# A change to a kernel

A Trainium2 kernel in raw Bass. Each change is traced through the code before it is run; then its result is given, and at the end why.

## The inputs

From the reference program:

~~~python
kernel_name = 'mk_xattn_ffn_d1_seqx_r8_9e6e47'
~~~

The reference program's inputs, by name, type and shape:

~~~text
x: float32 [16, 128, 256]
fside_S2_0: float32 [128]
ctx_2048: float32 [16, 128, 256]
L0_xattn_k: float32 [16, 256]
L0_ffn_Wg: float32 [16, 256]
L0_ffn_W1: float32 [16, 176, 256]
L0_ffn_W3: float32 [16, 176, 256]
L0_ffn_W2: float32 [16, 256, 176]
L0_ffn_Ws1: float32 [352, 256]
L0_ffn_Ws3: float32 [352, 256]
L0_ffn_Ws2: float32 [256, 352]
~~~

## The kernel

This version passes the check below. Parts that the changes do not touch are left out, as marked.

~~~python
from contextlib import ExitStack
import numpy as np
import concourse.bass as bass
from concourse import mybir
ALU = mybir.AluOpType
ACT = mybir.ActivationFunctionType
AX_X = mybir.AxisListType.X
F32 = mybir.dt.float32
BF16 = mybir.dt.bfloat16
I32 = mybir.dt.int32
U32 = mybir.dt.uint32
P = 128
B, D, L = 16, 128, 256
H, C = 16, 8
HH = H // 2
UNITS = B * D // P
LB = L // P
KV = HH * P
EPS = 1e-5
E, TOPK, G = 16, 4, 4
GE = E // G
TOP_G = 2
INTER = 176
HI = INTER // 2
NSH = 2
TOK = B * D
REGION = TOK + P
TILES = TOK * TOPK // P + E
ROW = L + 2 * E
SW = NSH * INTER
CHUNKS = tuple((c, min(P, SW - c)) for c in range(0, SW, P))
GT = 4
GROUPS = UNITS // GT
TB = GT
BATCHES = UNITS // TB
ROUTE0 = 6
KEEP_WARM = 16
WARM_UP = 40
LATE = 4
DEPTH = 4
LIVE = TILES - 1
RINGED = 64
LAST = LIVE - RINGED
PARTS = UNITS // 2
SOON = 4
def build(nc, x_d, ctx_d, ctxt_d, ctxr_d, toep_d, bias_d, wg_d, w13_d, w2_d, ws13_d, ws2_d, out_d):
    rows_d = nc.dram_tensor("rows_scratch", ((E + 1) * REGION, ROW), F32, kind="Internal").ap()
    y_d = nc.dram_tensor("y_scratch", (TOPK * TOK + 2 * E * P, L), F32, kind="Internal").ap()
    with ExitStack() as ctx:
        def sb(name, shape, dt=F32):
            return ctx.enter_context(nc.sbuf_tensor(name, shape, dt))
        def sem(name):
            return ctx.enter_context(nc.semaphore(name))
        heads_ps = [ctx.enter_context(nc.psum_tensor(f"heads{i}", [P, 1024], F32)) for i in range(2)]
        bank = [heads_ps[i // 2][:, i % 2 * 512:(i % 2 + 1) * 512] for i in range(4)]
        bank += [ctx.enter_context(nc.psum_tensor(f"bank{i}", [P, 512], F32)) for i in range(4, 8)]
        w13 = sb("w13", [P, E, LB, 2 * INTER])
        ws13 = sb("ws13", [P, LB, 2, SW])
        ws2 = sb("ws2", [P, len(CHUNKS), L])
        w2 = sb("w2", [HI, E, 2, L])
        wg = sb("wg", [P, LB, E])
        toep = sb("toep", [P, H, L])
        ctx_rep = sb("ctx_rep", [P, 2, HH, L])
        kv = sb("kv", [P, 2, LB, KV])
        prod = sb("prod", [P, 2, HH // 2, L])
        ctx_n = sb("ctx_n", [P, 2, L])
        ctx_tr = sb("ctx_tr", [P, 2, LB, P])
        v = sb("v", [P, 2, L])
        vc = sb("vc", [P, 2, L])
        skip = sb("skip", [P, 2, L])
        spread = sb("spread", [P, L])
        resid = sb("resid", [P, UNITS, L])
        rows = sb("rows", [P, UNITS, ROW])
        xn_tr_all = sb("xn_tr_all", [P, UNITS, LB, P])
        logits = sb("logits", [P, UNITS, E])
        ln1 = sb("ln1", [P, UNITS, 8])
        ln2 = sb("ln2", [P, UNITS, 8])
        eps = sb("eps", [P, 1])
        neg_half = sb("neg_half", [P, 1])
        ident = sb("ident", [P, P])
        sum_i = sb("sum_i", [P, 2, 32])
        blocks = sb("blocks", [P, P])
        skip_w = sb("skip_w", [P, 2, P])
        bias_c = sb("bias_c", [P, 2])
        before = sb("before", [P, P], BF16)
# ... lines 86 to 103 left out
        NE = TB * E
        SMALL = 192
        ROUTING = 18 * NE + SMALL
# ... lines 107 to 111 left out
        def carve(n):
            cut[0] += n
            return tf[:, cut[0] - n:cut[0]]
        xg = [carve(ROW) for _ in range(DEPTH)]
        x_tr = [carve(L).rearrange("p (b n) -> p b n", b=LB) for _ in range(2)]
        act1 = [carve(INTER) for _ in range(2)]
        hid = [carve(INTER) for _ in range(2)]
# ... lines 119 to 128 left out
        def parts(*mems):
            return [mem[:, at:at + 2 * L].rearrange("p (u l) -> p u l", u=2)
                    for mem, n in mems for at in range(0, n * 2 * L, 2 * L)]
        slot_parts = [parts((wide_rep, PARTS)), parts((xn_tr_all[:].rearrange("p u b n -> p (u b n)"), PARTS)),
                      parts((kv_flat, PARTS)),
                      parts((prod[:].rearrange("p g h l -> p (g h l)"), 4), (ws13[:].rearrange("p b w n -> p (b w n)"), 2),
                            (ctx_n[:].rearrange("p q l -> p (q l)"), 1), (ctx_tr[:].rearrange("p q b n -> p (q b n)"), 1))]
        y_ps = [mem[:, :].rearrange("p (h l) -> p h l", l=L) for mem in heads_ps]
        o_ps = bank[4][:, 0:L]
        g_ps = bank[5][:, 0:L]
        tr_ps = bank[6][:, 0:L].rearrange("p (b n) -> p b n", b=LB)
        xn_ps = bank[7][:, 0:L].rearrange("p (b n) -> p b n", b=LB)
        logit_ps = bank[7][:, 256:256 + E]
        rank_ps = [bank[i][:, at:at + NE].rearrange("p (t e) -> p t e", e=E) for i, at in
                   ((5, 256), (5, 256), (6, 0), (6, NE))]
        count_ps = bank[6][:, 256:256 + UNITS * E].rearrange("p (t e) -> p t e", e=E)
        up_ps = [bank[i][:, 0:2 * INTER] for i in (0, 1)]
        ht_ps = [bank[i][0:HI, 0:2 * P].rearrange("p (b n) -> p b n", b=2) for i in (2, 3)]
        dn_ps = [bank[i][:, 0:L] for i in (4, 5)]
        xt_ps = [bank[i][:, 0:L].rearrange("p (b n) -> p b n", b=LB) for i in (6, 7)]
        wait_taken = sem("wait_taken")
        toep_in = [sem(f"toep_in{n}") for n in range(4)]
        bias_in, wg_in, wsh_in, w_in = sem("bias_in"), sem("wg_in"), sem("wsh_in"), sem("w_in")
        x_in = [sem(f"x_in{n}") for n in range(5)]
        ctr_in, cn_in, cr_in = ([sem(f"{n}{q}") for q in range(2)] for n in ("ctx_tr_in", "ctx_n_in", "ctx_rep_in"))
        const = sem("const")
        skipw_ready, sums_ready = sem("skipw_ready"), sem("sums_ready")
        m1, q1, e1, p1, b1 = sem("mean1"), sem("square1"), sem("vareps1"), sem("rstd1"), sem("shift1")
        v_ready, vc_ready, vt_ps = sem("v_ready"), sem("vc_ready"), sem("vt_ps")
        kv_ready = sem("kv_ready")
        conv_done, prod_ready, even_done, sum_done = sem("conv_done"), sem("prod_ready"), sem("even_done"), sem("sum_done")
        g_done, skip_ready, xa_ready, resid_ready = sem("g_done"), sem("skip_ready"), sem("xa_ready"), sem("resid_ready")
        m2, q2, e2, p2, b2 = sem("mean2"), sem("square2"), sem("vareps2"), sem("rstd2"), sem("shift2")
        row_ready, xt_done, xnt_all = sem("row_ready"), sem("xt_done"), sem("xnt_all")
        logits_done, logits_ready = sem("logits_done"), sem("logits_ready")
        r = sem("route_step")
        counted, pad_ready = sem("counted"), sem("pad_ready")
        mx_sub, exp_done, sel_ready, rank_done, slots_ready, map_ready, placed = (
            sem("mx_sub"), sem("exp_done"), sem("sel_ready"), sem("rank_done"), sem("slots_ready"), sem("map_ready"), sem("placed"))
        scattered, padded = sem("scattered"), sem("padded")
        s_up, s_silu, s_hid, s_down = sem("shared_up"), sem("shared_silu"), sem("shared_hid"), sem("shared_down")
        rows_in = [sem(f"rows_in{b}") for b in range(DEPTH)]
        xtr_ps, xtr_ready, up_done, silu_done, hid_ready, ht_done, htr_ready, dn_done = (
            sem("xtr_ps"), sem("xtr_ready"), sem("up_done"), sem("silu_done"), sem("hid_ready"), sem("ht_done"),
            sem("htr_ready"), sem("dn_done"))
# ... lines 174 to 182 left out
        def v_forward(q):
            part = v[:, q, :]
            return bass.AP(part.tensor, part.offset + P - 1, [list(part.ap[0]), [P, LB], [-1, P]])
        def at_least(eng, s, n):
            if isinstance(n, int) and n <= 0:
                return
            eng.wait_ge(s, n)
        def part(eng):
            eng.sem_inc(wait_taken, 1)
# ... lines 192 to 197 left out
        def is_last(t):
            return isinstance(t, int) and t >= RINGED
        def multiplied(eng, n):
            if isinstance(n, int) and n > RINGED:
                eng.wait_ge(hid_last, n - RINGED)
            else:
                eng.wait_ge(hid_ready, n)
        def turned(eng, n):
            if isinstance(n, int) and n > RINGED:
                eng.wait_ge(htr_last, n - RINGED)
            else:
                eng.wait_ge(htr_ready, n)
        def has_own_rows(t):
            return isinstance(t, int) and t > RINGED
        C_IDENT, C_SUM, C_BLOCKS, C_ALL = 4, 5, 8, 19
        @block.sync
        def _(sp):
            def load_x(lo, hi, landed):
                sp.dma_start(resid[:, lo:hi, :], x_d[lo:hi].rearrange("u p l -> p u l")).then_inc(landed, 16)
            def load_tr(u):
                if u >= 2:
                    sp.wait_ge(kv_ready, u - 1)
                sp.dma_start(ctx_tr[:, u % 2, :, :].rearrange("p b n -> p (b n)"), ctxt_d[u]).then_inc(ctr_in[u % 2], 16)
            def load_n(u):
                if u >= 2:
                    sp.wait_ge(skip_ready, u - 1)
                    sp.wait_ge(vc_ready, u - 1)
                sp.dma_start(ctx_n[:, u % 2, :], ctx_d[u]).then_inc(cn_in[u % 2], 16)
            def load_rep(u):
                if u >= 2:
                    sp.wait_ge(prod_ready, (u - 1) * 2)
                sp.dma_start(ctx_rep[:, u % 2, :, :].rearrange("p h l -> p (h l)"), ctxr_d[u]).then_inc(cr_in[u % 2], 16)
# ... lines 230 to 234 left out
            def load_toep(q):
                for part in range(2):
                    h = q * HH + part * HH // 2
                    sp.dma_start(toep[:, h:h + HH // 2, :], toep_d[:, h:h + HH // 2, :]).then_inc(toep_in[2 * q + part], 16)
# ... lines 239 to 248 left out
            load_rep(1)
            sp.dma_start(wg[:], wg_d).then_inc(wg_in, 16)
            for u in range(2, UNITS):
                load_tr(u)
# ... lines 253 to 261 left out
            with sp.Fori(0, E - LATE) as e:
                load_expert(e, w_in)
            sp.wait_ge(slots_ready, BATCHES - 1)
            with sp.Fori(E - LATE, E) as e:
                load_expert(e, w_in)
# ... lines 267 to 280 left out
            def gather_last(j):
                at = sp.value_load(tile_row[0:1, bass.ds(j + RINGED, 1)], min_val=0, max_val=E * REGION)
                sp.dma_start(rows[:, bass.ds(j, 1), :].rearrange("p a r -> p (a r)"), rows_d[bass.ds(at, P)]
                             ).then_inc(last_in, 16)
# ... lines 285 to 309 left out
        def _(act):
            def moments(x, ln, u, m, sq, e):
                nc.scalar.activation(spread[:], x, ACT.Identity, scale=-1.0 / L, accum_out=ln[:, u, 0:1]).then_inc(m, 1)
                act.wait_ge(m, u + 1)
                nc.scalar.activation(spread[:], x, ACT.Square, bias=ln[:, u, 0:1], accum_out=ln[:, u, 1:2]
                                     ).then_inc(sq, 1)
                act.wait_ge(sq, u + 1)
                nc.scalar.activation(ln[:, u, 2:3], ln[:, u, 1:2], ACT.Identity, scale=1.0 / L, bias=eps[:]
                                     ).then_inc(e, 1)
            def moments1(u):
                act.wait_ge(x_in[0 if u < 2 else 1 if u < 4 else u // 4 + 1], 16)
                moments(resid[:, u, :], ln1, u, m1, q1, e1)
            def moments2(u):
                act.wait_ge(resid_ready, u + 1)
                moments(resid[:, u, :], ln2, u, m2, q2, e2)
            def shift1(u):
                act.wait_ge(p1, u + 1)
                nc.scalar.activation(ln1[:, u, 4:5], ln1[:, u, 0:1], ACT.Identity, scale=ln1[:, u, 3:4]).then_inc(b1, 1)
            def shift2(u):
                act.wait_ge(p2, u + 1)
                nc.scalar.activation(ln2[:, u, 4:5], ln2[:, u, 0:1], ACT.Identity, scale=ln2[:, u, 3:4]).then_inc(b2, 1)
            def norm1(u):
                act.wait_ge(b1, u + 1)
                if u >= 2:
                    act.wait_ge(vt_ps, u - 1)
                    act.wait_ge(vc_ready, u - 1)
                nc.scalar.activation(v_forward(u % 2), resid[:, u, :].rearrange("p (b n) -> p b n", b=LB), ACT.Identity,
                                     bias=ln1[:, u, 4:5], scale=ln1[:, u, 3:4]).then_inc(v_ready, 1)
            def norm2(u):
                act.wait_ge(b2, u + 1)
                nc.scalar.activation(rows[:, u, 0:L], resid[:, u, :], ACT.Identity,
                                     bias=ln2[:, u, 4:5], scale=ln2[:, u, 3:4]).then_inc(row_ready, 1)
            def copy_xn(u):
                act.wait_ge(xt_done, u + 1)
                nc.scalar.activation(xn_tr_all[:, u, :, :], xn_ps, ACT.Copy).then_inc(xnt_all, 1)
            def copy_logits(u):
                act.wait_ge(logits_done, u + 1)
                nc.scalar.activation(logits[:, u, :], logit_ps, ACT.Copy).then_inc(logits_ready, 1)
            def exponentials(b):
                act.wait_ge(mx_sub, b + 1)
                nc.scalar.activation(tmp[b][:, NE:2 * NE], tmp[b][:, 0:NE], ACT.Exp).then_inc(exp_done, 1)
            nc.scalar.preload_act_table(ACT.Identity)
            act.wait_ge(const, C_IDENT)
            for u in range(2):
                moments1(u)
                shift1(u)
                norm1(u)
            for u in range(UNITS):
                if u >= 2:
                    shift2(u - 2)
                    norm2(u - 2)
                if u >= 3:
                    copy_logits(u - 3)
                if u + 2 < UNITS:
                    moments1(u + 2)
                if u >= 2:
                    copy_xn(u - 2)
                if u >= 1:
                    moments2(u - 1)
                if u + 2 < UNITS:
                    shift1(u + 2)
                    norm1(u + 2)
                if u >= ROUTE0 and (u - ROUTE0) % TB == 0:
                    exponentials((u - ROUTE0) // TB)
            def src_tr(w, p):
                if not (isinstance(w, int) and w < 2):
                    act.wait_ge(up_done, w - 1)
                act.wait_ge(xtr_ps, w + 1)
                nc.scalar.activation(x_tr[p], xt_ps[p], ACT.Copy).then_inc(xtr_ready, 1)
            def silu(w, p):
                act.wait_ge(up_done, w + 1)
                if not (isinstance(w, int) and w < 2):
                    multiplied(act, w - 1)
                nc.scalar.activation(act1[p], up_ps[p][:, 0:INTER], ACT.Silu).then_inc(silu_done, 1)
            def store_y(t, p, b, before):
                act.wait_ge(dn_done, t + 1)
                at_least(act, y_sent[b], before * 16)
                nc.scalar.activation(y_sb[b], dn_ps[p], ACT.Copy).then_inc(y_ready, 1)
            def silu_shared(s):
                rows_c = CHUNKS[s % len(CHUNKS)][1]
                act.wait_ge(s_up, s + 1)
                if s >= 2:
                    act.wait_ge(s_hid, s - 1)
                nc.scalar.activation(act_s[s % 2][0:rows_c, :], bank[2 * (s % 2)][0:rows_c, :], ACT.Silu
                                     ).then_inc(s_silu, 1)
            act.wait_ge(sum_done, UNITS)
            shift2(UNITS - 2)
            norm2(UNITS - 2)
            copy_logits(UNITS - 3)
            moments2(UNITS - 1)
            silu_shared(0)
            shift2(UNITS - 1)
            norm2(UNITS - 1)
            copy_xn(UNITS - 2)
            silu_shared(1)
            copy_logits(UNITS - 2)
            copy_xn(UNITS - 1)
            silu_shared(2)
            copy_logits(UNITS - 1)
            exponentials(BATCHES - 1)
            nc.scalar.preload_act_table(ACT.Silu)
            for s in range(3, GROUPS * len(CHUNKS)):
                silu_shared(s)
            src_tr(0, 0)
            def routed_step(t, b, before):
                p = b % 2
                silu(t, p)
                src_tr(t + 1, 1 - p)
                if not (isinstance(t, int) and t < 2):
                    store_y(t - 2, p, (b - 2) % DEPTH, before if b >= 2 else before - 1)
            def copy_up(t, p):
                act.wait_ge(last_taken, t - RINGED + 1)
                nc.scalar.activation(up_sb[p], up_ps[p][:, INTER:], ACT.Identity, scale=picked_last[:, t - RINGED, 0:1]
                                     ).then_inc(up_copied, 1)
            def copy_h(w, p):
                act.wait_ge(ht_done, w + 1)
                act.wait_ge(dn_done, w - 1)
                nc.scalar.activation(hid_tr[p], ht_ps[p], ACT.Copy).then_inc(htr_last, 1)
            routed(act, routed_step)
            for t in range(RINGED, LIVE):
                p = t % 2
# ... lines 431 to 441 left out
        def _(pool):
            n = [0]
            def done(ins):
                n[0] += 1
                ins.then_inc(const, 1)
                pool.wait_ge(const, n[0])
# ... lines 448 to 459 left out
            def rstd1(u):
                pool.wait_ge(e1, u + 1)
                nc.gpsimd.tensor_tensor(ln1[:, u, 3:4], ln1[:, u, 2:3], neg_half[:], ALU.pow).then_inc(p1, 1)
            def rstd2(u):
                pool.wait_ge(e2, u + 1)
                nc.gpsimd.tensor_tensor(ln2[:, u, 3:4], ln2[:, u, 2:3], neg_half[:], ALU.pow).then_inc(p2, 1)
# ... lines 466 to 525 left out
            def send(t, b):
                pool.wait_ge(y_ready, t + 1)
                if is_last(t):
                    pool.wait_ge(last_dest, 1 if t < RINGED + SOON else 2)
                    dest = dest_last[:, t - RINGED:t - RINGED + 1]
                else:
# ... lines 532 to 553 left out
        def _(dve):
            def kv_blocks(u):
                dve.wait_ge(ctr_in[u % 2], 16 * (u // 2 + 1))
                dve.wait_ge(vt_ps, u + 1)
                if u >= 2:
                    dve.wait_ge(conv_done, 2 * (u - 1))
                nc.vector.tensor_tensor(
                    kv[:, u % 2, :, :].rearrange("p b (g i j) -> p (b g) i j", i=C, j=C),
                    tr_ps.rearrange("p b (g i) -> p (b g) i", i=C).unsqueeze(3).to_broadcast([P, LB * 2 * HH, C, C]),
                    ctx_tr[:, u % 2, :, :].rearrange("p b (g j) -> p (b g) j", j=C).unsqueeze(2)
                    .to_broadcast([P, LB * 2 * HH, C, C]), ALU.mult).then_inc(kv_ready, 1)
            def product(u, par):
                dve.wait_ge(conv_done, 2 * u + par + 1)
                if par == 0:
                    dve.wait_ge(cr_in[u % 2], 16 * (u // 2 + 1))
                if u >= 1:
                    dve.wait_ge(sum_done if par else even_done, u)
                nc.vector.tensor_tensor(prod[:, par, :, :], y_ps[par], ctx_rep[:, u % 2, par::2, :],
                                        ALU.mult).then_inc(prod_ready, 1)
            def add_x(u):
                dve.wait_ge(sum_done, u + 1)
                nc.vector.tensor_tensor(resid[:, u, :], o_ps, resid[:, u, :], ALU.add).then_inc(xa_ready, 1)
# ... lines 576 to 592 left out
            def then(ins):
                n[0] += 1
                ins.then_inc(r, 1)
                dve.wait_ge(r, n[0])
            def flat(b, i):
                return tmp[b][:, i * NE:(i + 1) * NE]
            def te(b, i):
                return flat(b, i).rearrange("p (t e) -> p t e", e=E)
            def tgg(b, i):
                return flat(b, i).rearrange("p (t g o) -> p t g o", g=G, o=G)
            def small(b, at, width):
                return tmp[b][:, 10 * NE + at:10 * NE + at + width]
            def onehot(b):
                return tmp[b][:, 10 * NE + SMALL:14 * NE + SMALL].rearrange("p (t k e) -> p t k e", t=TB, k=TOPK)
            def wide(b):
                return tmp[b][:, 14 * NE + SMALL:18 * NE + SMALL]
            def tiles_of(b):
                return slice(b * TB, (b + 1) * TB)
            def less_max(b):
                lg = logits[:, tiles_of(b), :]
                mx = small(b, 0, TB)
                dve.wait_ge(logits_ready, (b + 1) * TB)
                then(nc.vector.tensor_reduce(mx, lg, AX_X, ALU.max))
                nc.vector.tensor_tensor(te(b, 0), lg, mx.unsqueeze(2).to_broadcast([P, TB, E]),
                                        ALU.subtract).then_inc(mx_sub, 1)
            def scores(b):
                total, part_of = small(b, TB, TB), small(b, 2 * TB, TB)
                dve.wait_ge(exp_done, b + 1)
                then(nc.vector.tensor_reduce(total, te(b, 1), AX_X, ALU.add))
                then(nc.vector.reciprocal(part_of, total))
                then(nc.vector.tensor_tensor(te(b, 3), te(b, 1), part_of.unsqueeze(2).to_broadcast([P, TB, E]),
                                             ALU.mult))
            def groups(b):
                best = small(b, 32, TB * G)
                then(nc.vector.tensor_reduce(best, flat(b, 3).rearrange("p (n i) -> p n i", i=GE), AX_X, ALU.max))
                gm = best.rearrange("p (t g) -> p t g", g=G)
                other = gm.unsqueeze(2).to_broadcast([P, TB, G, G])
                own = gm.unsqueeze(3).to_broadcast([P, TB, G, G])
                then(nc.vector.tensor_tensor(tgg(b, 4), other, own, ALU.is_equal))
                then(nc.vector.tensor_tensor(tgg(b, 5), other, own, ALU.is_gt))
                dve.wait_ge(const, C_ALL)
                then(nc.vector.tensor_tensor(tgg(b, 4), tgg(b, 4), low[:].unsqueeze(1).to_broadcast([P, TB, G, G]),
                                             ALU.mult))
                then(nc.vector.tensor_tensor(tgg(b, 5), tgg(b, 4), tgg(b, 5), ALU.add))
            def keep_groups(b):
                rank, top = small(b, 64, TB * G), small(b, 96, TB * G)
                then(nc.vector.tensor_reduce(rank, flat(b, 5).rearrange("p (n o) -> p n o", o=G), AX_X, ALU.add))
                then(nc.vector.tensor_scalar(top, rank, TOP_G - 0.5, None, ALU.is_lt))
                kept = top.unsqueeze(2).to_broadcast([P, TB * G, GE])
                ng = lambda i: flat(b, i).rearrange("p (n i) -> p n i", i=GE)
                then(nc.vector.tensor_tensor(ng(4), ng(3), kept, ALU.mult))
                then(nc.vector.scalar_tensor_tensor(ng(5), kept, -1.0, ng(4), ALU.add, ALU.add))
            def choose(b):
                for t in range(TB):
                    last = nc.vector.max(top8[:, b * TB + t, :], te(b, 5)[:, t, :])
                then(last)
                for t in range(TB):
                    last = nc.vector.max_index(top_i[:, b * TB + t, :], top8[:, b * TB + t, :], te(b, 5)[:, t, :])
                then(last)
            def choices(b):
                idx_f = small(b, 128, TB * TOPK).rearrange("p (t k) -> p t k", k=TOPK)
                then(nc.vector.tensor_copy(idx_f, top_i[:, tiles_of(b), 0:TOPK]))
                then(nc.vector.tensor_tensor(onehot(b), idx_f.unsqueeze(3).to_broadcast([P, TB, TOPK, E]),
                                             io_e[:].unsqueeze(1).unsqueeze(1).to_broadcast([P, TB, TOPK, E]),
                                             ALU.is_equal))
            def marks(b):
                then(nc.vector.tensor_reduce(te(b, 7), onehot(b).rearrange("p t k e -> p t e k"), AX_X, ALU.add))
                nc.vector.tensor_copy(sel_bf[:, tiles_of(b), :], te(b, 7)).then_inc(sel_ready, 1)
            def places(b):
                out = rows[:, tiles_of(b), :]
                then(nc.vector.tensor_tensor(out[:, :, L:L + E], te(b, 7), te(b, 3), ALU.mult))
                idx_f, rank = (small(b, at, TB * TOPK).rearrange("p (t k) -> p t k", k=TOPK) for at in (128, 144))
                below = te(b, 8).rearrange("p t (k j) -> p t k j", k=TOPK)
                then(nc.vector.tensor_tensor(below, idx_f.unsqueeze(3).to_broadcast([P, TB, TOPK, TOPK]),
                                             idx_f.unsqueeze(2).to_broadcast([P, TB, TOPK, TOPK]), ALU.is_gt))
                then(nc.vector.tensor_reduce(rank, below, AX_X, ALU.add))
                wv = wide(b).rearrange("p (t k e) -> p t k e", k=TOPK, e=E)
                then(nc.vector.tensor_tensor(wv, onehot(b), rank.unsqueeze(3).to_broadcast([P, TB, TOPK, E]), ALU.mult))
                then(nc.vector.tensor_reduce(te(b, 9), wide(b).rearrange("p (t k e) -> p t e k", k=TOPK, e=E), AX_X,
                                             ALU.add))
                nc.vector.scalar_tensor_tensor(out[:, :, L + E:], te(b, 9), float(TOK),
                                                    io_tok[:, tiles_of(b)].unsqueeze(2).to_broadcast([P, TB, E]),
                                                    ALU.mult, ALU.add).then_inc(placed, 1)
            def slot_of_expert(b):
                dve.wait_ge(rank_done, b + 1)
                then(nc.vector.tensor_tensor(te(b, 2), rank_ps[b],
                                             io_reg[:].unsqueeze(1).to_broadcast([P, TB, E]), ALU.add))
# ... lines 680 to 689 left out
            def rows_per_expert():
                dve.wait_ge(counted, 1)
                then(nc.vector.tensor_reduce(cnt, count_ps[0:1].rearrange("p t e -> p e t"), AX_X, ALU.add))
                nc.vector.tensor_tensor(pad_at[:], cnt, io_reg[0:1, :], ALU.add).then_inc(pad_ready, 1)
# ... lines 694 to 704 left out
            def tile_owner():
                then(nc.vector.tensor_tensor(wide_m, io_t[:].unsqueeze(2).to_broadcast([1, TILES, E]),
                                             upto[0].unsqueeze(1).to_broadcast([1, TILES, E]), ALU.is_ge))
            def count_owner():
                then(nc.vector.tensor_reduce(meta[:, 2, :], wide_m, AX_X, ALU.add))
            def tiles_before():
                then(nc.vector.tensor_tensor(wide_m, wide_m, tiles_e.unsqueeze(1).to_broadcast([1, TILES, E]),
                                             ALU.mult))
            def count_before():
                then(nc.vector.tensor_reduce(meta[:, 3, :], wide_m, AX_X, ALU.add))
# ... lines 715 to 729 left out
            def tile_experts():
                then(nc.vector.tensor_scalar(meta[:, 5, :], meta[:, 2, :], E - 0.5, None, ALU.is_gt))
                then(nc.vector.scalar_tensor_tensor(meta[:, 3, :], meta[:, 4, :], float(-E), meta[:, 5, :],
                                                    ALU.add, ALU.mult))
                nc.vector.tensor_tensor(tile_e[:], meta[:, 3, :], meta[:, 2, :], ALU.add).then_inc(map_ready, 1)
            for u in range(UNITS):
                b, stage = (u - ROUTE0) // TB, (u - ROUTE0) % TB
                if b >= 0 and stage == 0:
                    if b >= 1:
                        places(b - 1)
                    less_max(b)
                if b >= 0 and stage == 1:
                    scores(b)
                    groups(b)
                if b >= 0 and stage == 2:
                    keep_groups(b)
                    choose(b)
                if b >= 0 and stage == 3:
                    choices(b)
                    marks(b)
                product(u, 0)
                if u >= 1:
                    add_x(u - 1)
                if b >= 0 and stage == 3:
                    dve.wait_ge(g_done, u + 1)
                    slot_of_expert(b)
                skip_term(u)
                if b >= 0 and stage == 3:
                    slots(b)
                if u + 1 < UNITS:
                    kv_blocks(u + 1)
                product(u, 1)
            def hidden(t, p, b):
                dve.wait_ge(silu_done, t + 1)
                if not (isinstance(t, int) and t < 2):
                    dve.wait_ge(ht_done, t - 1)
                dve.wait_ge(taken, t + 1)
                nc.vector.scalar_tensor_tensor(hid[p], act1[p], picked[:, b, 0:1], up_ps[p][:, INTER:],
                                               ALU.mult, ALU.mult).then_inc(hid_ready, 1)
            def copy_h(w, p):
                dve.wait_ge(ht_done, w + 1)
                if not (isinstance(w, int) and w < 2):
                    dve.wait_ge(dn_done, w - 1)
                nc.vector.tensor_copy(hid_tr[p], ht_ps[p]).then_inc(htr_ready, 1)
            def hidden_shared(s):
                g, c = divmod(s, len(CHUNKS))
                rows_c = CHUNKS[c][1]
                dve.wait_ge(s_silu, s + 1)
                if g >= 2:
                    dve.wait_ge(s_down, GT * (g - 1))
                nc.vector.tensor_tensor(hid_s[g % 2][0:rows_c, c, :], act_s[s % 2][0:rows_c, :],
                                        bank[2 * (s % 2) + 1][0:rows_c, :], ALU.mult).then_inc(s_hid, 1)
            def add_z(u):
                dve.wait_ge(s_down, u + 1)
                nc.vector.tensor_tensor(resid[:, u, :], dn_ps[u % 2], resid[:, u, :], ALU.add).then_inc(z_added, 1)
            def take(t, b, before):
                src = xg[b]
                dve.wait_ge(rows_in[b], before * 16 + 16)
                if not (isinstance(t, int) and t < DEPTH):
                    dve.wait_ge(dest_ready, t + (1 - DEPTH))
                e = dve.value_load(tile_e[0:1, bass.ds(t, 1)], min_val=0, max_val=E - 1)
                nc.vector.tensor_copy(picked[:, b, :].unsqueeze(2),
                                      src[:, L:].rearrange("p (i e) -> p i e", e=E)[:, :, bass.ds(e, 1)]
                                      ).then_inc(taken, 1)
            def place(t, b, before):
                at_least(dve, y_sent[b], before * 16)
                nc.vector.tensor_copy(dest_i[b][:, 0:1], picked[:, b, 1:2]).then_inc(dest_ready, 1)
            add_x(UNITS - 1)
            hidden_shared(0)
            keep_groups(2)
            choose(2)
            choices(2)
            hidden_shared(1)
            marks(2)
            places(2)
            hidden_shared(2)
            slot_of_expert(2)
            slots(2)
            less_max(3)
            hidden_shared(3)
            add_z(0)
            add_z(1)
            scores(3)
            groups(3)
            keep_groups(3)
            hidden_shared(4)
# ... lines 816 to 876 left out
            for k in range(TOPK):
                if k < TOPK - 1:
                    dve.wait_ge(slot_in[k], 16 * PARTS)
                for i in range(PARTS):
# ... lines 881 to 885 left out
                    nc.vector.tensor_tensor(to, to, slot_parts[k][i], ALU.add
                                            ).then_inc(finished if k == TOPK - 1 else added, 1)
        @block.tensor
        def _(pe):
            def transpose_v(u):
                pe.wait_ge(v_ready, u + 1)
                if u >= 1:
                    pe.wait_ge(kv_ready, u)
                for blk in range(LB):
                    last = nc.tensor.transpose(tr_ps[:, blk, :], v[:, u % 2, blk * P:(blk + 1) * P], ident[:])
                last.then_inc(vt_ps, 1)
            def convolve(u, par):
                q = u % 2
                if par == 0:
                    if u < 2:
                        pe.wait_ge(toep_in[2 * q], 16)
                        pe.wait_ge(toep_in[2 * q + 1], 16)
                    pe.wait_ge(kv_ready, u + 1)
                if u >= 1:
                    pe.wait_ge(prod_ready, 2 * u - 1 + par)
                for i in range(HH // 2):
                    h = par + 2 * i
                    nc.tensor.matmul(y_ps[par][:, i, :], kv[:, q, 0, h * P:(h + 1) * P], toep[:, q * HH + h, :],
                                     start=True, stop=False)
                    last = nc.tensor.matmul(y_ps[par][:, i, P:], kv[:, q, 1, h * P:(h + 1) * P],
                                            toep[:, q * HH + h, 0:P], start=False, stop=True)
                last.then_inc(conv_done, 1)
            def sums(u, par):
                if u == 0:
                    pe.wait_ge(sums_ready, 2)
                pe.wait_ge(prod_ready, 2 * u + 1 + par)
                if par == 0 and u >= 1:
                    pe.wait_ge(xa_ready, u)
                for c in range(4):
                    last = nc.tensor.matmul(bank[4][32 * c:32 * c + 32, 0:L], sum_i[:, par, :],
                                            prod[:, par, c, :], start=par == 0, stop=par == 1)
                last.then_inc(sum_done if par else even_done, 1)
            def skip_sum(u):
                if u == 0:
                    pe.wait_ge(skipw_ready, 2)
                pe.wait_ge(vc_ready, u + 1)
                if u >= 1:
                    pe.wait_ge(skip_ready, u)
                nc.tensor.matmul(g_ps, skip_w[:, u % 2, :], vc[:, u % 2, :], start=True, stop=True).then_inc(g_done, 1)
            def transpose_xn(u):
                pe.wait_ge(row_ready, u + 1)
                if u >= 1:
                    pe.wait_ge(xnt_all, u)
                    pe.wait_ge(logits_ready, u)
                for blk in range(LB):
                    last = nc.tensor.transpose(xn_ps[:, blk, :], rows[:, u, blk * P:(blk + 1) * P], ident[:])
                last.then_inc(xt_done, 1)
            def router(u):
                if u == 0:
                    pe.wait_ge(wg_in, 16)
                pe.wait_ge(xnt_all, u + 1)
                for blk in range(LB):
                    last = nc.tensor.matmul(logit_ps, xn_tr_all[:, u, blk, :], wg[:, blk, :],
                                            start=blk == 0, stop=blk == LB - 1)
                last.then_inc(logits_done, 1)
            def ranks(b):
                lo, hi = b * TB, (b + 1) * TB
                pe.wait_ge(sel_ready, b + 1)
                if b < 2:
                    pe.wait_ge(skip_ready, ROUTE0 + TB * b + 3)
                else:
                    pe.wait_ge(kv_ready, UNITS)
                nc.tensor.matmul(rank_ps[b], before[:], sel_bf[:, lo:hi, :], start=True, stop=False)
                for t in range(hi - 1):
                    to = max(t + 1, lo)
                    last = nc.tensor.matmul(rank_ps[b][:, to - lo:, :], ones[:],
                                            sel_bf[:, t:t + 1, :].to_broadcast([P, hi - to, E]),
                                            start=False, stop=t == hi - 2)
                last.then_inc(rank_done, 1)
            pe.wait_ge(const, C_IDENT)
            for _ in range(WARM_UP):
                nc.tensor.transpose(y_ps[1][:, 0, 0:P], ident[:], ident[:])
            transpose_v(0)
            for u in range(UNITS):
                convolve(u, 0)
                if u >= 1:
                    sums(u - 1, 0)
                    sums(u - 1, 1)
                if u >= ROUTE0 and (u - ROUTE0) % TB == 3:
                    ranks((u - ROUTE0) // TB)
                skip_sum(u)
                if u + 1 < UNITS:
                    transpose_v(u + 1)
                if u >= 2:
                    transpose_xn(u - 2)
                convolve(u, 1)
                if u >= 2:
                    router(u - 2)
            expert_of = [pe.alloc_register(f"expert_of{b}") for b in range(DEPTH)]
            def up(t, p, b):
                pe.reg_load(expert_of[b], tile_e[0:1, bass.ds(t, 1)])
                e = pe.snap(expert_of[b], min_val=0, max_val=E - 1)
                if not (isinstance(t, int) and t < 2):
                    multiplied(pe, t - 1)
                pe.wait_ge(xtr_ready, t + 1)
                for blk in range(LB):
                    last = nc.tensor.matmul(up_ps[p], x_tr[p][:, blk, :],
                                            w13[:, bass.ds(e, 1), blk, :].rearrange("p a n -> p (a n)"),
                                            start=blk == 0, stop=blk == LB - 1)
                last.then_inc(up_done, 1)
            def turn_h(w, p):
                multiplied(pe, w + 1)
                if not (isinstance(w, int) and w < 2):
                    turned(pe, w - 1)
                for c in range(2):
                    last = nc.tensor.transpose(ht_ps[p][:, c, :], hid[p][:, c * HI:(c + 1) * HI], ident[:])
                last.then_inc(ht_done, 1)
            def turn_x(t, p, b, before):
                if has_own_rows(t):
                    src = rows[:, t - RINGED, :]
                    pe.wait_ge(last_in, 16 * (LAST - 1))
                else:
                    src = xg[b]
                    pe.wait_ge(rows_in[b], before * 16 + 16)
                if not (isinstance(t, int) and t < 2):
                    pe.wait_ge(xtr_ready, t - 1)
                for blk in range(LB):
                    last = nc.tensor.transpose(xt_ps[p][:, blk, :], src[:, blk * P:(blk + 1) * P], ident[:])
                last.then_inc(xtr_ps, 1)
            def up_shared(s):
                g, c = divmod(s, len(CHUNKS))
                c0, rows_c = CHUNKS[c]
                if s >= 2:
                    pe.wait_ge(s_hid, s - 1)
                pe.wait_ge(xnt_all, GT * (g + 1))
                for w in range(2):
                    for blk in range(LB):
                        last = nc.tensor.matmul(
                            bank[2 * (s % 2) + w][0:rows_c, :].rearrange("p (u n) -> p u n", u=GT),
                            ws13[:, blk, w, c0:c0 + rows_c], xn_tr_all[:, GT * g:GT * (g + 1), blk, :],
                            start=blk == 0, stop=blk == LB - 1)
                last.then_inc(s_up, 1)
            def down_shared(u):
                g, i = divmod(u, GT)
                pe.wait_ge(s_hid, len(CHUNKS) * (g + 1))
                if u >= 2:
                    pe.wait_ge(z_added, u - 1)
                for c, (_, rows_c) in enumerate(CHUNKS):
                    last = nc.tensor.matmul(dn_ps[u % 2], hid_s[g % 2][0:rows_c, c, i * P:(i + 1) * P],
                                            ws2[0:rows_c, c, :], start=c == 0, stop=c == len(CHUNKS) - 1)
                last.then_inc(s_down, 1)
            def down(t, p, b):
                e = pe.snap(expert_of[b], min_val=0, max_val=E - 1)
                if not (isinstance(t, int) and t < 2):
                    pe.wait_ge(y_ready, t - 1)
                turned(pe, t + 1)
                for c in range(2):
                    last = nc.tensor.matmul(dn_ps[p], hid_tr[p][:, c, :],
                                            w2[:, bass.ds(e, 1), c, :].rearrange("p a n -> p (a n)"),
                                            start=c == 0, stop=c == 1)
                last.then_inc(dn_done, 1)
            sums(UNITS - 1, 0)
            sums(UNITS - 1, 1)
            pe.wait_ge(wsh_in, 48)
            pe.wait_ge(prod_ready, 2 * UNITS)
            up_shared(0)
            transpose_xn(UNITS - 2)
            up_shared(1)
            router(UNITS - 2)
            transpose_xn(UNITS - 1)
            up_shared(2)
            router(UNITS - 1)
            ranks(2)
            up_shared(3)
            pe.wait_ge(xa_ready, UNITS)
            pe.wait_ge(skip_ready, UNITS)
            for s in range(4, GROUPS * len(CHUNKS) + 1):
                g, c = divmod(s - 1, len(CHUNKS))
                if c < 2:
                    down_shared(GT * (g - 1) + 2 * c)
                    down_shared(GT * (g - 1) + 2 * c + 1)
                if s == 6:
                    ranks(3)
                    nc.tensor.matmul(count_ps, ones[:], sel_bf[:], start=True, stop=True).then_inc(counted, 1)
                if s < GROUPS * len(CHUNKS):
                    up_shared(s)
            for u in range(UNITS - GT, UNITS):
                down_shared(u)
            pe.wait_ge(w_in, 32 * E)
            pe.wait_ge(map_ready, 1)
            pe.wait_ge(logits_ready, UNITS)
            for _ in range(KEEP_WARM):
                nc.tensor.transpose(xt_ps[1][:, 0, :], ident[:], ident[:])
            turn_x(0, 0, 0, 0)
            pe.wait_ge(z_added, UNITS)
            def routed_step(t, b, before):
                p = b % 2
                up(t, p, b)
                if not (isinstance(t, int) and t == LIVE - 1):
                    turn_x(t + 1, 1 - p, (b + 1) % DEPTH, before + 1 if b == DEPTH - 1 else before)
                if not (isinstance(t, int) and t < 2):
                    down(t - 2, p, (b - 2) % DEPTH)
                if not (isinstance(t, int) and t == 0):
                    turn_h(t - 1, 1 - p)
            routed(pe, routed_step)
# ... lines 1086 to 1090 left out
def kernel(x, fside_S2_0, ctx_2048, L0_xattn_k, L0_ffn_Wg, L0_ffn_W1, L0_ffn_W3, L0_ffn_W2, L0_ffn_Ws1, L0_ffn_Ws3,
# ... lines 1092 to 1094 left out
    def tiles(a):
        a = np.asarray(a).reshape(B // 2, 2, 2, HH, C, L).transpose(0, 2, 3, 1, 4, 5)
        return a.reshape(UNITS, P, L)
    ctx_u = tiles(ctx_2048)
    ctx_g = np.asarray(ctx_2048).reshape(B // 2, 2, 2, HH, C, L).transpose(0, 2, 1, 4, 3, 5)
    up_w = np.concatenate([np.asarray(L0_ffn_W1), np.asarray(L0_ffn_W3)], axis=1)
    up_s = np.stack([np.asarray(L0_ffn_Ws1), np.asarray(L0_ffn_Ws3)])
    arrays = {
        "x_in": tiles(x),
        "ctx_in": ctx_u,
        "ctxt_in": ctx_u.reshape(UNITS, P, LB, P)[:, :, :, ::-1].transpose(0, 3, 2, 1).reshape(UNITS, P, L),
        "ctxr_in": np.repeat(ctx_g.reshape(UNITS, 2 * C, HH * L), C, axis=1),
        "toep_in": np.lib.stride_tricks.sliding_window_view(
            np.pad(np.asarray(L0_xattn_k), ((0, 0), (P - 1, 0))), L, axis=1).transpose(1, 0, 2),
        "bias_in": np.repeat(np.asarray(fside_S2_0).reshape(2, HH, 1, C), 2, axis=2).reshape(2, P).T,
        "wg_in": np.asarray(L0_ffn_Wg).T.reshape(LB, P, E).transpose(1, 0, 2),
        "w13_in": up_w.reshape(E, 2 * INTER, LB, P).transpose(3, 0, 2, 1),
        "w2_in": np.asarray(L0_ffn_W2).reshape(E, L, 2, HI).transpose(3, 0, 2, 1),
        "ws13_in": up_s.reshape(2, SW, LB, P).transpose(3, 2, 0, 1),
        "ws2_in": np.asarray(L0_ffn_Ws2).T,
    }
    arrays = {n: np.ascontiguousarray(a) for n, a in arrays.items()}
    nc = bacc.Bacc("TRN2", target_bir_lowering=False, num_devices=1, dynamic_dma_scratch_size=8192)
    ins = [nc.dram_tensor(n, a.shape, mybir.dt.from_np(a.dtype), kind="ExternalInput").ap() for n, a in arrays.items()]
    out = nc.dram_tensor("out", (UNITS, P, L), F32, kind="ExternalOutput").ap()
    build(nc, *ins, out)
    got = run_bass_kernel_spmd(nc, [arrays], core_ids=[0]).results[0]["out"]
    got = np.asarray(got).reshape(B // 2, 2, HH, 2, C, L).transpose(0, 3, 1, 2, 4, 5)
    return np.ascontiguousarray(got.reshape(B, D, L))
~~~

## The check

Each version is built for the chip and then run in the instruction-level simulator with its race detector on. The run must end, and the outputs must be finite and agree with the reference within bounds. A version can fail by a data race, a semaphore race, a deadlock, NaN or inf, wrong values, a read of memory that it has not written, or a refusal by the build. The simulator fills memory that was never written with NaN and refuses most reads of bytes that still belong to an earlier tile.

## Change 1, to the kernel above

~~~diff
--- before.py
+++ after.py
@@ -58,7 +58,8 @@
         ws13 = sb("ws13", [P, LB, 2, SW])
         ws2 = sb("ws2", [P, len(CHUNKS), L])
         w2 = sb("w2", [HI, E, 2, L])
-        wg = sb("wg", [P, LB, E])
+        wg = sb("wg", [P, LB, 2 * E])
+        logits_tr = sb("logits_tr", [P, P])
         toep = sb("toep", [P, H, L])
         ctx_rep = sb("ctx_rep", [P, 2, HH, L])
         kv = sb("kv", [P, 2, LB, KV])
@@ -138,7 +139,8 @@
         g_ps = bank[5][:, 0:L]
         tr_ps = bank[6][:, 0:L].rearrange("p (b n) -> p b n", b=LB)
         xn_ps = bank[7][:, 0:L].rearrange("p (b n) -> p b n", b=LB)
-        logit_ps = bank[7][:, 256:256 + E]
+        lgt_ps = bank[7][:, 256:256 + P]
+        lg_ps = bank[7][:, 256 + P:256 + 2 * P].rearrange("p (t e) -> p t e", t=TB)
         rank_ps = [bank[i][:, at:at + NE].rearrange("p (t e) -> p t e", e=E) for i, at in
                    ((5, 256), (5, 256), (6, 0), (6, NE))]
         count_ps = bank[6][:, 256:256 + UNITS * E].rearrange("p (t e) -> p t e", e=E)
@@ -161,6 +163,7 @@
         m2, q2, e2, p2, b2 = sem("mean2"), sem("square2"), sem("vareps2"), sem("rstd2"), sem("shift2")
         row_ready, xt_done, xnt_all = sem("row_ready"), sem("xt_done"), sem("xnt_all")
         logits_done, logits_ready = sem("logits_done"), sem("logits_ready")
+        lgt_done, lgt_copied = sem("logits_tr_done"), sem("logits_tr_copied")
         r = sem("route_step")
         counted, pad_ready = sem("counted"), sem("pad_ready")
         mx_sub, exp_done, sel_ready, rank_done, slots_ready, map_ready, placed = (
@@ -342,9 +345,15 @@
             def copy_xn(u):
                 act.wait_ge(xt_done, u + 1)
                 nc.scalar.activation(xn_tr_all[:, u, :, :], xn_ps, ACT.Copy).then_inc(xnt_all, 1)
-            def copy_logits(u):
-                act.wait_ge(logits_done, u + 1)
-                nc.scalar.activation(logits[:, u, :], logit_ps, ACT.Copy).then_inc(logits_ready, 1)
+            def copy_lgt(b):
+                act.wait_ge(lgt_done, b + 1)
+                if b >= 1:
+                    act.wait_ge(logits_done, b)
+                nc.scalar.activation(logits_tr[:], lgt_ps, ACT.Copy).then_inc(lgt_copied, 1)
+            def copy_logits(b):
+                act.wait_ge(logits_done, b + 1)
+                nc.scalar.activation(logits[:, b * TB:(b + 1) * TB, :], lg_ps[:, :, 0:E], ACT.Copy
+                                     ).then_inc(logits_ready, 1)
             def exponentials(b):
                 act.wait_ge(mx_sub, b + 1)
                 nc.scalar.activation(tmp[b][:, NE:2 * NE], tmp[b][:, 0:NE], ACT.Exp).then_inc(exp_done, 1)
@@ -355,11 +364,16 @@
                 shift1(u)
                 norm1(u)
             for u in range(UNITS):
+                b, stage = (u - ROUTE0) // TB, (u - ROUTE0) % TB
+                if b >= 0 and stage == 0:
+                    copy_lgt(b)
+                if b >= 0 and stage == 1:
+                    exponentials(b)
                 if u >= 2:
                     shift2(u - 2)
                     norm2(u - 2)
-                if u >= 3:
-                    copy_logits(u - 3)
+                if b >= 0 and stage == 0:
+                    copy_logits(b)
                 if u + 2 < UNITS:
                     moments1(u + 2)
                 if u >= 2:
@@ -369,8 +383,6 @@
                 if u + 2 < UNITS:
                     shift1(u + 2)
                     norm1(u + 2)
-                if u >= ROUTE0 and (u - ROUTE0) % TB == 0:
-                    exponentials((u - ROUTE0) // TB)
             def src_tr(w, p):
                 if not (isinstance(w, int) and w < 2):
                     act.wait_ge(up_done, w - 1)
@@ -395,17 +407,16 @@
             act.wait_ge(sum_done, UNITS)
             shift2(UNITS - 2)
             norm2(UNITS - 2)
-            copy_logits(UNITS - 3)
             moments2(UNITS - 1)
             silu_shared(0)
             shift2(UNITS - 1)
             norm2(UNITS - 1)
             copy_xn(UNITS - 2)
             silu_shared(1)
-            copy_logits(UNITS - 2)
             copy_xn(UNITS - 1)
             silu_shared(2)
-            copy_logits(UNITS - 1)
+            copy_lgt(BATCHES - 1)
+            copy_logits(BATCHES - 1)
             exponentials(BATCHES - 1)
             nc.scalar.preload_act_table(ACT.Silu)
             for s in range(3, GROUPS * len(CHUNKS)):
@@ -611,7 +622,7 @@
             def less_max(b):
                 lg = logits[:, tiles_of(b), :]
                 mx = small(b, 0, TB)
-                dve.wait_ge(logits_ready, (b + 1) * TB)
+                dve.wait_ge(logits_ready, b + 1)
                 then(nc.vector.tensor_reduce(mx, lg, AX_X, ALU.max))
                 nc.vector.tensor_tensor(te(b, 0), lg, mx.unsqueeze(2).to_broadcast([P, TB, E]),
                                         ALU.subtract).then_inc(mx_sub, 1)
@@ -737,11 +748,8 @@
                 if b >= 0 and stage == 0:
                     if b >= 1:
                         places(b - 1)
-                    less_max(b)
-                if b >= 0 and stage == 1:
-                    scores(b)
+                if b >= 0 and stage == 2:
                     groups(b)
-                if b >= 0 and stage == 2:
                     keep_groups(b)
                     choose(b)
                 if b >= 0 and stage == 3:
@@ -750,6 +758,8 @@
                 product(u, 0)
                 if u >= 1:
                     add_x(u - 1)
+                if b >= 0 and stage == 1:
+                    scores(b)
                 if b >= 0 and stage == 3:
                     dve.wait_ge(g_done, u + 1)
                     slot_of_expert(b)
@@ -759,6 +769,8 @@
                 if u + 1 < UNITS:
                     kv_blocks(u + 1)
                 product(u, 1)
+                if b >= 0 and stage == 0:
+                    less_max(b)
             def hidden(t, p, b):
                 dve.wait_ge(silu_done, t + 1)
                 if not (isinstance(t, int) and t < 2):
@@ -931,18 +943,25 @@
                 pe.wait_ge(row_ready, u + 1)
                 if u >= 1:
                     pe.wait_ge(xnt_all, u)
-                    pe.wait_ge(logits_ready, u)
                 for blk in range(LB):
                     last = nc.tensor.transpose(xn_ps[:, blk, :], rows[:, u, blk * P:(blk + 1) * P], ident[:])
                 last.then_inc(xt_done, 1)
-            def router(u):
-                if u == 0:
+            def router(b):
+                if b == 0:
                     pe.wait_ge(wg_in, 16)
-                pe.wait_ge(xnt_all, u + 1)
+                else:
+                    pe.wait_ge(lgt_copied, b)
+                pe.wait_ge(xnt_all, TB * (b + 1))
                 for blk in range(LB):
-                    last = nc.tensor.matmul(logit_ps, xn_tr_all[:, u, blk, :], wg[:, blk, :],
-                                            start=blk == 0, stop=blk == LB - 1)
-                last.then_inc(logits_done, 1)
+                    for t in range(TB):
+                        last = nc.tensor.matmul(lgt_ps[32 * t:32 * t + 32, :], wg[:, blk, :], xn_tr_all[:, TB * b + t, blk, :],
+                                                start=blk == 0, stop=blk == LB - 1)
+                last.then_inc(lgt_done, 1)
+            def turn_logits(b):
+                pe.wait_ge(lgt_copied, b + 1)
+                if b >= 1:
+                    pe.wait_ge(logits_ready, b)
+                nc.tensor.transpose(lg_ps.rearrange("p t e -> p (t e)"), logits_tr[:], ident[:]).then_inc(logits_done, 1)
             def ranks(b):
                 lo, hi = b * TB, (b + 1) * TB
                 pe.wait_ge(sel_ready, b + 1)
@@ -968,14 +987,16 @@
                     sums(u - 1, 1)
                 if u >= ROUTE0 and (u - ROUTE0) % TB == 3:
                     ranks((u - ROUTE0) // TB)
+                if u >= ROUTE0 and (u - ROUTE0) % TB == 0:
+                    turn_logits((u - ROUTE0) // TB)
                 skip_sum(u)
                 if u + 1 < UNITS:
                     transpose_v(u + 1)
                 if u >= 2:
                     transpose_xn(u - 2)
                 convolve(u, 1)
-                if u >= 2:
-                    router(u - 2)
+                if u >= 2 and (u - 2) % TB == TB - 1:
+                    router((u - 2) // TB)
             expert_of = [pe.alloc_register(f"expert_of{b}") for b in range(DEPTH)]
             def up(t, p, b):
                 pe.reg_load(expert_of[b], tile_e[0:1, bass.ds(t, 1)])
@@ -1046,11 +1067,11 @@
             up_shared(0)
             transpose_xn(UNITS - 2)
             up_shared(1)
-            router(UNITS - 2)
             transpose_xn(UNITS - 1)
             up_shared(2)
-            router(UNITS - 1)
+            router(BATCHES - 1)
             ranks(2)
+            turn_logits(BATCHES - 1)
             up_shared(3)
             pe.wait_ge(xa_ready, UNITS)
             pe.wait_ge(skip_ready, UNITS)
@@ -1068,7 +1089,7 @@
                 down_shared(u)
             pe.wait_ge(w_in, 32 * E)
             pe.wait_ge(map_ready, 1)
-            pe.wait_ge(logits_ready, UNITS)
+            pe.wait_ge(logits_ready, BATCHES)
             for _ in range(KEEP_WARM):
                 nc.tensor.transpose(xt_ps[1][:, 0, :], ident[:], ident[:])
             turn_x(0, 0, 0, 0)
@@ -1107,7 +1128,7 @@
         "toep_in": np.lib.stride_tricks.sliding_window_view(
             np.pad(np.asarray(L0_xattn_k), ((0, 0), (P - 1, 0))), L, axis=1).transpose(1, 0, 2),
         "bias_in": np.repeat(np.asarray(fside_S2_0).reshape(2, HH, 1, C), 2, axis=2).reshape(2, P).T,
-        "wg_in": np.asarray(L0_ffn_Wg).T.reshape(LB, P, E).transpose(1, 0, 2),
+        "wg_in": np.pad(np.asarray(L0_ffn_Wg).T.reshape(LB, P, E).transpose(1, 0, 2), ((0, 0), (0, 0), (0, E))),
         "w13_in": up_w.reshape(E, 2 * INTER, LB, P).transpose(3, 0, 2, 1),
         "w2_in": np.asarray(L0_ffn_W2).reshape(E, L, 2, HI).transpose(3, 0, 2, 1),
         "ws13_in": up_s.reshape(2, SW, LB, P).transpose(3, 2, 0, 1),
~~~

### Trace

1. Hunks in order.
- `wg` widens to [P, LB, 32]; `logits_tr` [P, 128] is new.
- Bank 7 now holds `xn_ps` 0:256, `lgt_ps` 256:384 and `lg_ps` 384:512.
- New semaphores `lgt_done` and `lgt_copied`.
- ACT: `copy_lgt(b)` is new and `copy_logits` is per batch. `exponentials` moves to the top of stage 1; tail calls are changed.
- DVE: `less_max` waits for `b + 1` and moves to the end of stage 0. `scores` follows `add_x` in stage 1, and `groups` moves from stage 1 to stage 2.
- PE: `transpose_xn` loses its `logits_ready` wait. `router(b)` is per batch and `turn_logits(b)` is new; loop and tail calls are changed.
- The final wait is `logits_ready, BATCHES`; `wg_in` is padded with E zeros.

2. Are the sizes sound? `wg` grows by 128 bytes per partition and `logits_tr` by 512, which is 640 in all. The full sum cannot be formed, because lines 86 to 103 are left out. The DMA into `wg[:]` takes `wg_d` of shape [128, 2, 32] from `np.pad`, which matches. The new semaphores are two more single names. No refusal is visible here.

3. Are the router matmuls legal? The stationary operand `wg[:, blk, :]` is 128 by 32 and the moving operand is 128 by 128. The output is partitions 32t to 32t+31, 128 columns, 512 bytes inside bank 7. Starts 0/32/64/96 are legal column tiles. With `blk` outer, four groups are open at once, each in its own quadrant. The Trainium skill's page PSUM — Partial Sum Buffer says `first_mm` clears the bank only on the quadrants written. The `start=True` of t=1 therefore leaves quadrant 0's bits alone, and blk 1 adds properly.

4. Are the values right after the turn? Partition 32t+e of `logits_tr` holds expert e, unit t; padded rows are zero, not NaN. The transpose puts them at column 32t+e. The view "p (t e) -> p t e" with t=4 gives e of width 32, and `lg_ps[:, :, 0:E]` picks 16. `logits[:, 4b:4b+4, :]` has the same shape. This closes well.

5. Do the new waits make progress? At u=5 PE ends with `router(0)` on `xnt_all >= 4`, and ACT's u=5 pass runs `copy_xn(3)`. At u=6 `copy_lgt(0)` meets `lgt_done >= 1`, then PE's `turn_logits(0)` meets `lgt_copied >= 1`. DVE runs `less_max(0)` after `product(6, 1)`, and ACT's `exponentials(0)` at u=7 follows. `scores(0)` in DVE's u=7 waits for `exp_done 1`. At u=9 and u=13 router waits for `lgt_copied` 1 and 2, already met. In the tail, `router(3)`, `copy_lgt(3)`, `turn_logits(3)` and `copy_logits(3)` chain forward. No cycle shows in printed lines.

6. `logits_tr` is a single buffer. `copy_lgt(1)` waits for `logits_done 1`, so the transpose that read batch 0 is finished. `router(1)` overwrites `lgt_ps` only after `lgt_copied 1`. Both are closed by those waits.

7. Can ACT read bank 7 while PE writes it? Take u=6. PE runs convolve(6,0), sums(5,·), `turn_logits(0)`, `skip_sum(6)`, `transpose_v(7)`, `transpose_xn(4)`. ACT runs `copy_lgt(0)`, shift2(4), norm2(4), `copy_logits(0)`, moments1(8), `copy_xn(4)`.
`transpose_xn(4)` writes bank 7, columns 0:256, on all quadrants. Its waits are `row_ready >= 5` and `xnt_all >= 4`. `row_ready` reaches 5 at norm2(4), which stands before `copy_logits(0)` in ACT's stream; `xnt_all` reached 4 at u=5. `copy_logits(0)` reads bank 7, columns 384:512, on all quadrants, and waits only for `logits_done >= 1`.

8. Does another wait on the way order them? `skip_sum(6)` waits for `vc_ready 7` and `skip_ready 6`. `transpose_v(7)` waits for `v_ready 8` (ACT's norm1(7), in its u=5 pass) and `kv_ready 7` (DVE's u=5 pass). None comes after `copy_logits(0)`. The first DVE use of `logits_ready 1` is `less_max(0)`, after `product(6, 1)`. That product needs convolve(6,1), which PE issues after `transpose_xn(4)`. Nothing orders the pair. The removed line `pe.wait_ge(logits_ready, u)` had done so.

9. Does it matter that the columns differ? The same PSUM page says a TensorE write against a ScalarE read on one bank and quadrant collides even at disjoint columns. Here norm2(4)'s increment releases PE just as ACT arrives at the copy, so overlap is natural. The passing code respects this rule elsewhere: `dve.wait_ge(g_done, u + 1)` stands before `slot_of_expert`'s read of bank 5. The pattern repeats at u=10 and u=14.

10. Are the DVE stages complete for every batch? b=0 has u=6..9 and b=1 has u=10..13. b=2 has only u=14 and u=15, because UNITS=16. `groups(b)` now runs at stage 2, which would be u=16 for b=2. The tail goes `add_x`, `hidden_shared(0)`, `keep_groups(2)`, `choose(2)`, with no `groups(2)`. So `keep_groups(2)` reduces `flat(2, 5)`, which batch 2 never wrote.

11. What would that give? The definition of `tmp` is left out, so those bytes may be unwritten or stale. Stale bytes would give wrong group ranks, finite but wrong. Batch 2's choices are then spoiled, but only after u=15.

12. Remaining tail: the KEEP_WARM transposes into bank 7 wait for `logits_ready, BATCHES`, which closes them. `transpose_xn(14)` follows `router(2)` and `turn_logits(2)`. `copy_logits(2)` was done in ACT's u=14 pass, before the `copy_xn(12)` that PE has waited on.

13. Weighing: two faults stand. The missing `groups(2)` is certain and spoils values, but late. The unordered bank 7 pair at u=6 has no ordering path at all, so an ordering check meets it on any schedule, and it comes much earlier. The forecast is a data race, bank 7, `transpose_xn(4)` against `copy_logits(0)`. The second candidate is wrong values from batch 2's routing.

Verdict before the run: it fails with a data race (chance of passing: 3 in 100).

### Result

The version failed with a data race.

~~~text
PsumBankConflict: PSUM bank conflict (core 0): Activation READ(bank7) and the earlier PE WRITE(bank7) both use PSUM bank 7, partitions 0-31, and nothing orders them: the earlier instruction is PE instruction #234 and engine Activation is only synchronized with PE instructions through #229.
Prior Instruction I-3810 :  PE Matmult out=[dt.float32@bank7_set+128:[[512, 128], [1, 128]]] in=[dt.float32@ident_set:[[128, 128], [1, 128]], dt.float32@rows_set+1280:[[4608, 128], [1, 128]]] start_tensor_calc=True stop_tensor_calc=True is_transpose=True tile_size=(128, 128) tile_position=(0, 0)  update:S[xt_done]++1
Current Instruction I-878 : ACT Activation wait:S[logits_done]>=1 out=[dt.float32@logits_set:[[256, 128], [1, 64]]] in=[dt.float32@bank7_set+384:[[512, 128], [32, 4], [1, 16]], 0, 1, 0] func=ActivationFunctionType.Copy  update:S[logits_ready]++1
~~~

## Trying a fix

Step 7 found it: PE #234, writing bank 7 from column 128, is block 1 of `transpose_xn(4)`; Activation's read at column 384 is `copy_logits(0)`, synchronized only through PE #229. The transpose must wait per batch. Step 10's missing `groups(2)` is restored too.

~~~diff
--- before.py
+++ after.py
@@ -809,4 +809,5 @@
             add_x(UNITS - 1)
             hidden_shared(0)
+            groups(2)
             keep_groups(2)
             choose(2)
@@ -944,4 +945,6 @@
                 if u >= 1:
                     pe.wait_ge(xnt_all, u)
+                if u >= TB:
+                    pe.wait_ge(logits_ready, u // TB)
                 for blk in range(LB):
                     last = nc.tensor.transpose(xn_ps[:, blk, :], rows[:, u, blk * P:(blk + 1) * P], ident[:])
~~~

Units 4, 8 and 12 now wait for `logits_ready` 1, 2 and 3, each raised by a copy that needs only the already issued `turn_logits`. Units 14 and 15 still ask for 3, so no cycle appears. `groups(2)` fills `flat(2, 5)` before its reader, and `exp_done` was already awaited by `scores(2)`. The remaining risk lies in left-out lines that may depend on the moved stages or on space; a pass is likely. Chance of passing: 85 in 100.

The patched version passed the check.

The pass bears out the wait with `groups(2)` restored; neither hunk ran alone, nor the patched version on a chip. The wait cures the race by putting the transpose after the copy; PE's later instructions stand behind that wait too. "needs only the already issued `turn_logits`" is too narrow: ACT also runs shift2 and norm2 first, which `row_ready` already demands.

## Why change 1 failed

The deciding rule comes from the Trainium skill's page PSUM — Partial Sum Buffer: a TensorE write and a ScalarE read of one bank and quadrant at the same time collide even at disjoint columns. On a chip an overlap would raise `PSUM_COLLISION` and mostly give wrong read data (not run). Before the change `pe.wait_ge(logits_ready, u)` kept the pair apart. For the second fault: a stage moved past the loop's end must reappear in the tail.

The trace in hindsight. The forecast was right. Step 7 decided it, and steps 8 and 9 closed the other orderings and the disjoint columns. Step 8 rests partly on left-out lines, since the increments of `vc_ready` and `skip_ready` are not printed; the message settles that doubt with "nothing orders them". Step 10's second fault was not reached by the failing run; the patched version adds `groups(2)` before `keep_groups(2)`. Its effect, which step 11 left open because `tmp` is not printed, stays not run.

To carry over. When a change drops a PE wait because a small PSUM result moved to new columns, check every other-engine access to that bank against the next PE write to it: disjoint columns in one bank and quadrant still need an ordering. When a stage moves later in a loop, check that the tail still runs it for the last batches.
